# Start-up and first-FFN scheduling of the MoE weight splitting and of the first layer-norm statistics

A Trainium2 kernel in raw Bass, reviewed for correctness before it was run.

## The reference

~~~python
import numpy as np
import jax
import jax.numpy as jnp
def _softmax(x, axis=-1):
    return jax.nn.softmax(x, axis=axis)
def _gelu(x):
    return jax.nn.gelu(x, approximate=True)
def _silu(x):
    return jax.nn.silu(x)
def _sigmoid(x):
    return jax.nn.sigmoid(x)
def _layernorm(x, axis=-1, eps=1e-05):
    m = jnp.mean(x, axis=axis, keepdims=True)
    v = jnp.var(x, axis=axis, keepdims=True)
    return (x - m) / jnp.sqrt(v + eps)
def _scatter_add(tgt, idx, src, axis=0):
    return tgt.at[idx].add(src)
def _segment_sum(src, seg, n):
    return jax.ops.segment_sum(src, seg, n)
kernel_name = 'mk_macaron_d2_jaxref_r8_507706'
def setup_inputs(seed: int=0):
    np.random.seed(seed)
    _w = jnp.asarray
    def _L0_attn_setup():
        import jax, jax.numpy as jnp
        import numpy as np
        DIM = 128
        HEADS = 16
        HEAD_DIM = DIM // HEADS
        B, S = (4, 512)
        key = jax.random.key(seed)
        ks = jax.random.split(key, 8)
        sc = 1.0 / np.sqrt(DIM)
        return {'x': jax.random.normal(ks[0], (B, S, DIM), dtype=jnp.float32), 'Wq': jax.random.normal(ks[1], (DIM, DIM), dtype=jnp.float32) * sc, 'Wk': jax.random.normal(ks[2], (DIM, DIM), dtype=jnp.float32) * sc, 'Wv': jax.random.normal(ks[3], (DIM, DIM), dtype=jnp.float32) * sc, 'Wp': jax.random.normal(ks[4], (DIM, DIM), dtype=jnp.float32) * sc, 'bp': jnp.zeros((DIM,), dtype=jnp.float32), 'conv_w': jax.random.normal(ks[5], (DIM, 3), dtype=jnp.float32) * (1.0 / np.sqrt(3.0)), 'conv_b': jnp.zeros((DIM,), dtype=jnp.float32)}
    _L0_attn_in = _L0_attn_setup()
    def _L0_ffn_setup():
        import jax, jax.numpy as jnp
        import numpy as np
        B, S, H, F, G = (8, 256, 128, 512, 128)
        EPS = 1e-05
        def _dequant(q, scales, g):
            K, N = q.shape
            w = (q.astype(jnp.float32) - 128.0).reshape(K // g, g, N) * scales[:, None, :]
            return w.reshape(K, N)
        key = jax.random.key(seed)
        ks = jax.random.split(key, 8)
        x = jax.random.normal(ks[0], (B, S, H), dtype=jnp.float32)
        ln_gamma = jnp.ones((H,), jnp.float32)
        ln_beta = jnp.zeros((H,), jnp.float32)
        fc1_q = jax.random.randint(ks[1], (H, F), 0, 32, dtype=jnp.int32)
        fc2_q = jax.random.randint(ks[2], (F, H), 0, 32, dtype=jnp.int32)
        fc1_scales = jax.random.uniform(ks[3], (H // G, F), jnp.float32) * 0.02 + 0.001
        fc2_scales = jax.random.uniform(ks[4], (F // G, H), jnp.float32) * 0.02 + 0.001
        fc1_bias = jax.random.normal(ks[5], (F,), jnp.float32) * 0.02
        fc2_bias = jax.random.normal(ks[6], (H,), jnp.float32) * 0.02
        return {'x': x, 'ln_gamma': ln_gamma, 'ln_beta': ln_beta, 'fc1_q': fc1_q, 'fc1_scales': fc1_scales, 'fc1_bias': fc1_bias, 'fc2_q': fc2_q, 'fc2_scales': fc2_scales, 'fc2_bias': fc2_bias}
    _L0_ffn_in = _L0_ffn_setup()
    def _L1_attn_setup():
        import jax, jax.numpy as jnp
        import numpy as np
        N_HEAD = 16
        ROPE_BASE = 10000.0
        def _rotate_half(t):
            d = t.shape[-1] // 2
            return jnp.concatenate([-t[..., d:], t[..., :d]], axis=-1)
        def _rope_cos_sin(T, D, dtype):
            half = D // 2
            theta = 1.0 / ROPE_BASE ** (jnp.arange(half, dtype=dtype) / half)
            pos = jnp.arange(T, dtype=dtype)
            freqs = pos[:, None] * theta[None, :]
            cos = jnp.repeat(jnp.cos(freqs), 2, axis=-1)
            sin = jnp.repeat(jnp.sin(freqs), 2, axis=-1)
            return (cos, sin)
        key = jax.random.key(seed)
        k1, k2, k3 = jax.random.split(key, 3)
        B, T, C = (2, 256, 128)
        x = jax.random.normal(k1, (B, T, C), dtype=jnp.float32)
        w_qkv = jax.random.normal(k2, (C, 3 * C), dtype=jnp.float32) * C ** (-0.5)
        w_proj = jax.random.normal(k3, (C, C), dtype=jnp.float32) * C ** (-0.5)
        return {'x': x, 'w_qkv': w_qkv, 'w_proj': w_proj}
    _L1_attn_in = _L1_attn_setup()
    def _L1_ffn_setup():
        import jax, jax.numpy as jnp
        import numpy as np
        B, S, D = (4, 256, 128)
        E = 16
        K = 2
        F = 64
        FS = 256
        key = jax.random.key(seed)
        ks = jax.random.split(key, 9)
        s = 0.02
        return {'hidden_states': jax.random.normal(ks[0], (B, S, D), jnp.float32), 'router_w': jax.random.normal(ks[1], (E, D), jnp.float32) * s, 'Wg': jax.random.normal(ks[2], (E, D, F), jnp.float32) * s, 'Wu': jax.random.normal(ks[3], (E, D, F), jnp.float32) * s, 'Wd': jax.random.normal(ks[4], (E, F, D), jnp.float32) * s, 'Sg': jax.random.normal(ks[5], (D, FS), jnp.float32) * s, 'Su': jax.random.normal(ks[6], (D, FS), jnp.float32) * s, 'Sd': jax.random.normal(ks[7], (FS, D), jnp.float32) * s, 'shared_gate_w': jax.random.normal(ks[8], (D, 1), jnp.float32) * s}
    _L1_ffn_in = _L1_ffn_setup()
    _d = {'L0_attn_x': _L0_attn_in['x'], 'L0_attn_Wq': _L0_attn_in['Wq'], 'L0_attn_Wk': _L0_attn_in['Wk'], 'L0_attn_Wv': _L0_attn_in['Wv'], 'L0_attn_Wp': _L0_attn_in['Wp'], 'L0_attn_bp': _L0_attn_in['bp'], 'L0_attn_conv_w': _L0_attn_in['conv_w'], 'L0_attn_conv_b': _L0_attn_in['conv_b'], 'L0_ffn_ln_gamma': _L0_ffn_in['ln_gamma'], 'L0_ffn_ln_beta': _L0_ffn_in['ln_beta'], 'L0_ffn_fc1_q': _L0_ffn_in['fc1_q'], 'L0_ffn_fc1_scales': _L0_ffn_in['fc1_scales'], 'L0_ffn_fc1_bias': _L0_ffn_in['fc1_bias'], 'L0_ffn_fc2_q': _L0_ffn_in['fc2_q'], 'L0_ffn_fc2_scales': _L0_ffn_in['fc2_scales'], 'L0_ffn_fc2_bias': _L0_ffn_in['fc2_bias'], 'L1_attn_w_qkv': _L1_attn_in['w_qkv'], 'L1_attn_w_proj': _L1_attn_in['w_proj'], 'L1_ffn_router_w': _L1_ffn_in['router_w'], 'L1_ffn_Wg': _L1_ffn_in['Wg'], 'L1_ffn_Wu': _L1_ffn_in['Wu'], 'L1_ffn_Wd': _L1_ffn_in['Wd'], 'L1_ffn_Sg': _L1_ffn_in['Sg'], 'L1_ffn_Su': _L1_ffn_in['Su'], 'L1_ffn_Sd': _L1_ffn_in['Sd'], 'L1_ffn_shared_gate_w': _L1_ffn_in['shared_gate_w']}
    _x0 = _d['L0_attn_x']
    _d['L0_attn_x'] = jax.random.normal(jax.random.fold_in(jax.random.key(seed), 1), (2, 1024, 128), dtype=_x0.dtype)
    del _x0
    return _d
def reference(L0_attn_x, L0_attn_Wq, L0_attn_Wk, L0_attn_Wv, L0_attn_Wp, L0_attn_bp, L0_attn_conv_w, L0_attn_conv_b, L0_ffn_ln_gamma, L0_ffn_ln_beta, L0_ffn_fc1_q, L0_ffn_fc1_scales, L0_ffn_fc1_bias, L0_ffn_fc2_q, L0_ffn_fc2_scales, L0_ffn_fc2_bias, L1_attn_w_qkv, L1_attn_w_proj, L1_ffn_router_w, L1_ffn_Wg, L1_ffn_Wu, L1_ffn_Wd, L1_ffn_Sg, L1_ffn_Su, L1_ffn_Sd, L1_ffn_shared_gate_w):
    def _L0_attn_ref(x, Wq, Wk, Wv, Wp, bp, conv_w, conv_b):
        import jax, jax.numpy as jnp
        import numpy as np
        DIM = 128
        HEADS = 16
        HEAD_DIM = DIM // HEADS
        B, S = (4, 512)
        b, s, d = x.shape
        def split_heads(t):
            return t.reshape(b, s, HEADS, HEAD_DIM).transpose(0, 2, 1, 3)
        q = split_heads(x @ Wq.T)
        k = split_heads(x @ Wk.T)
        v = split_heads(x @ Wv.T)
        q = jax.nn.elu(q) + 1.0
        k = jax.nn.elu(k) + 1.0
        kv_state = jnp.einsum('bhnd,bhne->bhde', k, v)
        k_state = k.sum(axis=2)
        attn_out = jnp.einsum('bhnd,bhde->bhne', q, kv_state)
        denom = jnp.maximum(jnp.einsum('bhnd,bhd->bhn', q, k_state), 1e-06)[..., None]
        attn_out = (attn_out / denom).transpose(0, 2, 1, 3).reshape(b, s, d)
        xp = jnp.pad(x, ((0, 0), (1, 1), (0, 0)))
        local = xp[:, :-2, :] * conv_w[:, 0] + xp[:, 1:-1, :] * conv_w[:, 1] + xp[:, 2:, :] * conv_w[:, 2] + conv_b
        return (attn_out + local) @ Wp.T + bp
    def _L0_ffn_ref(x, ln_gamma, ln_beta, fc1_q, fc1_scales, fc1_bias, fc2_q, fc2_scales, fc2_bias):
        import jax, jax.numpy as jnp
        import numpy as np
        B, S, H, F, G = (8, 256, 128, 512, 128)
        EPS = 1e-05
        def _dequant(q, scales, g):
            K, N = q.shape
            w = (q.astype(jnp.float32) - 128.0).reshape(K // g, g, N) * scales[:, None, :]
            return w.reshape(K, N)
        residual = x
        mu = jnp.mean(x, axis=-1, keepdims=True)
        var = jnp.mean(jnp.square(x - mu), axis=-1, keepdims=True)
        h = (x - mu) * jax.lax.rsqrt(var + EPS) * ln_gamma + ln_beta
        hf = h.reshape(-1, H)
        w1 = _dequant(fc1_q, fc1_scales, G)
        y = hf @ w1 + fc1_bias
        y = jax.nn.silu(y)
        w2 = _dequant(fc2_q, fc2_scales, G)
        z = y @ w2 + fc2_bias
        return residual + 0.5 * z.reshape(residual.shape)
    def _L1_attn_ref(x, w_qkv, w_proj):
        import jax, jax.numpy as jnp
        import numpy as np
        N_HEAD = 16
        ROPE_BASE = 10000.0
        def _rotate_half(t):
            d = t.shape[-1] // 2
            return jnp.concatenate([-t[..., d:], t[..., :d]], axis=-1)
        def _rope_cos_sin(T, D, dtype):
            half = D // 2
            theta = 1.0 / ROPE_BASE ** (jnp.arange(half, dtype=dtype) / half)
            pos = jnp.arange(T, dtype=dtype)
            freqs = pos[:, None] * theta[None, :]
            cos = jnp.repeat(jnp.cos(freqs), 2, axis=-1)
            sin = jnp.repeat(jnp.sin(freqs), 2, axis=-1)
            return (cos, sin)
        B, T, C = x.shape
        H = N_HEAD
        D = C // H
        scale = D ** (-0.5)
        qkv = x @ w_qkv
        q, k, v = jnp.split(qkv, 3, axis=-1)
        to_heads = lambda t: t.reshape(B, T, H, D).transpose(0, 2, 1, 3)
        q, k, v = (to_heads(q), to_heads(k), to_heads(v))
        cos, sin = _rope_cos_sin(T, D, x.dtype)
        q = q * cos + _rotate_half(q) * sin
        k = k * cos + _rotate_half(k) * sin
        att = jnp.einsum('bhtd,bhsd->bhts', q, k) * scale
        causal = jnp.tril(jnp.ones((T, T), dtype=bool))
        att = jnp.where(causal, att, jnp.finfo(att.dtype).min)
        att = jax.nn.softmax(att, axis=-1)
        y = jnp.einsum('bhts,bhsd->bhtd', att, v)
        y = y.transpose(0, 2, 1, 3).reshape(B, T, C)
        return y @ w_proj
    def _L1_ffn_ref(hidden_states, router_w, Wg, Wu, Wd, Sg, Su, Sd, shared_gate_w):
        import jax, jax.numpy as jnp
        import numpy as np
        B, S, D = (4, 256, 128)
        E = 16
        K = 2
        F = 64
        FS = 256
        b, s, d = hidden_states.shape
        x = hidden_states.reshape(-1, d)
        T = x.shape[0]
        logits = jnp.einsum('td,ed->te', x.astype(jnp.float32), router_w.astype(jnp.float32))
        probs = jax.nn.softmax(logits, axis=-1)
        top_w, top_i = jax.lax.top_k(probs, K)
        top_w = top_w / jnp.sum(top_w, axis=-1, keepdims=True)
        top_w = top_w.astype(x.dtype)
        dense_w = jnp.zeros((T, E), x.dtype).at[jnp.arange(T)[:, None], top_i].add(top_w)
        def body(acc, params):
            wg, wu, wd, cw = params
            h = jax.nn.silu(x @ wg) * (x @ wu)
            return (acc + cw[:, None] * (h @ wd), None)
        expert_out, _ = jax.lax.scan(body, jnp.zeros_like(x), (Wg, Wu, Wd, dense_w.T))
        shared = jax.nn.silu(x @ Sg) * (x @ Su) @ Sd
        shared = jax.nn.sigmoid(x @ shared_gate_w) * shared
        out = expert_out + shared
        return out.reshape(b, s, d)
    x = L0_attn_x
    x = x + 0.5 * _L0_ffn_ref(_layernorm(x, axis=-1), L0_ffn_ln_gamma, L0_ffn_ln_beta, L0_ffn_fc1_q, L0_ffn_fc1_scales, L0_ffn_fc1_bias, L0_ffn_fc2_q, L0_ffn_fc2_scales, L0_ffn_fc2_bias)
    x = x + _L0_attn_ref(_layernorm(x, axis=-1), L0_attn_Wq, L0_attn_Wk, L0_attn_Wv, L0_attn_Wp, L0_attn_bp, L0_attn_conv_w, L0_attn_conv_b)
    x = x + 0.5 * _L0_ffn_ref(_layernorm(x, axis=-1), L0_ffn_ln_gamma, L0_ffn_ln_beta, L0_ffn_fc1_q, L0_ffn_fc1_scales, L0_ffn_fc1_bias, L0_ffn_fc2_q, L0_ffn_fc2_scales, L0_ffn_fc2_bias)
    x = x + 0.5 * _L1_ffn_ref(_layernorm(x, axis=-1), L1_ffn_router_w, L1_ffn_Wg, L1_ffn_Wu, L1_ffn_Wd, L1_ffn_Sg, L1_ffn_Su, L1_ffn_Sd, L1_ffn_shared_gate_w)
    x = x + _L1_attn_ref(_layernorm(x, axis=-1), L1_attn_w_qkv, L1_attn_w_proj)
    x = x + 0.5 * _L1_ffn_ref(_layernorm(x, axis=-1), L1_ffn_router_w, L1_ffn_Wg, L1_ffn_Wu, L1_ffn_Wd, L1_ffn_Sg, L1_ffn_Su, L1_ffn_Sd, L1_ffn_shared_gate_w)
    return x
_drawn_inputs = setup_inputs
def setup_inputs(seed=0):
    import zlib
    import numpy as np
    out = dict(_drawn_inputs(seed))
    spreads = {'L0_attn_bp': (0.0, 0.696),
     'L0_attn_conv_b': (0.0, 0.326),
     'L0_ffn_ln_gamma': (1.0, 0.2),
     'L0_ffn_ln_beta': (0.0, 0.1)}
    factors = {'L0_attn_Wq': 5.612,
     'L0_attn_Wv': 4.074,
     'L0_ffn_fc1_bias': 8.0,
     'L0_ffn_fc2_bias': 8.0,
     'L1_attn_w_qkv': 8.0,
     'L1_attn_w_proj': 8.0,
     'L1_ffn_router_w': 8.0,
     'L1_ffn_Wg': 8.0,
     'L1_ffn_Wu': 8.0,
     'L1_ffn_Wd': 8.0,
     'L1_ffn_Sg': 8.0,
     'L1_ffn_Su': 8.0,
     'L1_ffn_Sd': 8.0,
     'L1_ffn_shared_gate_w': 8.0}
    for name, (base, spread) in spreads.items():
        noise = np.random.default_rng([zlib.crc32(name.encode()), seed]).standard_normal(out[name].shape)
        drawn = base * np.exp(spread * noise) if base else spread * noise
        out[name] = jnp.asarray(drawn.astype(out[name].dtype))
    for name, factor in factors.items():
        out[name] = (out[name] * factor).astype(out[name].dtype)
    return out
~~~

## The kernel before

This version passed the check below.

Parts that the change does not touch are left out, as marked.

~~~python
import concourse.bass as bass
from concourse import mybir
from contextlib import ExitStack
F32 = mybir.dt.float32
F32R = mybir.dt.float32r
BF16 = mybir.dt.bfloat16
I32 = mybir.dt.int32
U32 = mybir.dt.uint32
ALU = mybir.AluOpType
ACT = mybir.ActivationFunctionType
AX = mybir.AxisListType
P = 128
D = 128
B, S = 2, 1024
TILES = B * S // P
CT = 4
CW = CT * P
NC = TILES // CT
H, HD = 16, 8
F = 512
FB = F // P
E_, FE, FS = 16, 64, 256
NU = E_ * FE // P + FS // P
NR = E_ + 1
EPS = 1e-5
TB = S // P
G, GH = 4, 4
SL = 32
SCALE = HD ** -0.5
FFN0, LIN, FFN1, MOE0, CAUSAL, MOE1 = range(6)
FFNS = (FFN0, FFN1)
MOES = (MOE0, MOE1)
W_Q, W_KV, W_QKV, W_R, W_END = 0, 128, 384, 768, 786
C_ID, C_MA, C_MB, C_BM, C_HS, C_IO, C_COS, C_SIN, C_SEL = 0, 128, 256, 384, 512, 528, 544, 608, 672
C_END = C_SEL + NU * P
S_S1, S_B1, S_GA, S_BE, S_CW, S_CB, S_END = 0, 4, 8, 9, 10, 13, 14
R_B2, R_BP, R_S2, R_END = 0, 128, 256, 768
B_BLOCKS = [(c, j) for c in range(2) for j in range(4 * c + 4)]
A_BLOCKS = [(3, 0), (2, 0), (1, 0), (0, 0), (4, 0), (5, 0), (6, 0), (7, 0), (7, 1), (6, 1), (5, 1), (4, 1)]
NBLK = len(B_BLOCKS)
BLOCK_ORDER = (("score", 0), ("max", 0), ("score", 1), ("mask", 0), ("mask", 1), ("max", 1), ("score", 2),
               ("mask", 2), ("max", 2), ("sums", None), ("score", 3), ("mask", 3), ("max", 3))
S_DEEP, A_DEEP = 3, 3
STEPS = B * G
def schedule():
# ... lines 46 to 56 left out
    for s in range(-1, STEPS + 1):
# ... lines 58 to 62 left out
        if 0 <= s < STEPS:
            for c, k in ((0, 4), (1, 12)):
# ... lines 65 to 70 left out
                if s % G == G - 1:
# ... lines 72 to 74 left out
                    put("dve", s, k + 7, "update", 4 * CAUSAL + 2 * (s // G) + c)
    put("dve", -1, 5, "norm", 19)
    for L, k in ((18, 2), (19, 8)):
        for engine in ("pe", "act", "dve"):
# ... lines 79 to 89 left out
    for L, k in ((20, 7), (21, 10)):
        put("dve", 4, k, "moments", L)
        put("pool", 4, k, "norm", L)
        put("dve", 4, k + 2, "norm", L)
    for engine in ("pe", "act", "dve"):
        put(engine, 7, 2, "ln", 20)
# ... lines 96 to 102 left out
HOOKS = schedule()
def early():
# ... lines 105 to 107 left out
    c2 = 2 * NU
    put("dve", c2 + 2, "norm", 16)
    put("dve", c2 + 3, "moments", 17)
    put("dve", c2 + 6, "norm", 17)
    for engine in ("pe", "act", "dve"):
        put(engine, c2 + 3, "ln", 16)
# ... lines 114 to 126 left out
EARLY = early()
def macaron(nc, x_in, wa_in, wp_in, gw_in, uw_in, dw_in, q1_in, q2_in, small_in, rows_in, const_in, out):
    ctx = ExitStack()
    with ctx:
        def sb(name, shape, dt=F32):
            return ctx.enter_context(nc.sbuf_tensor(name, shape, dt))
        def sem(name):
            return ctx.enter_context(nc.semaphore(name))
# ... lines 135 to 149 left out
        stg = late[:, :].rearrange("p (r h n) -> p r h n", r=2, h=2 * H)
        gh = sb("gh", [P, NU * P], F32R)
        gl = sb("gl", [P, NU * P], F32R)
        vh = sb("vh", [P, NU * P], F32R)
        vl = sb("vl", [P, NU * P], F32R)
        dw = sb("dw", [P, NU, D])
        small = sb("small", [P, S_END])
# ... lines 157 to 166 left out
        rope = sb("rope", [P, 2, TB, HD])
        sel = sb("sel", [3 * NR, NU, P], BF16)
        VX = 2 * TB * H * (HD + 1)
        arena = sb("arena", [P, 2 * GH * CW + VX])
# ... lines 171 to 173 left out
        su = work[:, 6 * CW:8 * CW].rearrange("p (r n) -> p r n", r=2)
        w2 = work[:, 5 * CW:6 * CW].rearrange("p (k d) -> p k d", k=FB)
        o = CW
        qkv1 = work[:, o:o + 6 * D].rearrange("p (r n) -> p r n", r=2); o += 6 * D
# ... lines 178 to 184 left out
        assert o <= 8 * CW
        lg = sb("lg", [P, CT, NR + 1])
        m8 = sb("m8", [P, CT, 8])
        ix = sb("ix", [P, CT, 8], U32)
# ... lines 189 to 192 left out
        oh = sb("oh", [P, 2, CT, E_])
        cw = sb("cw", [P, CT, NR])
        cr = sb("cr", [P, 2, CT, NR])
        cs = sb("cs", [P, CT, 3, NR], BF16)
        cwt = sb("cwt", [3 * NR, 2, CW], BF16)
        qta = sb("qta", [P, G + 2, S], F32R)
        kt = sb("kt", [P, G + 2, S], F32R)
# ... lines 200 to 202 left out
        raw_a = arena[:, 0:W_END]
        raw_c = arena[:, 1024:1024 + C_END]
        raw_g = arena[:, 3072:3072 + NU * P]
        raw_u = arena[:, 4352:4352 + NU * P]
        rows = arena[:, 5632:5632 + R_END]
        raw_q = work[:, 0:2 * F].bitcast(I32).rearrange("p (a n) -> p a n", a=2)
        w1f = work[:, 2 * F:3 * F]
        PADS = S + 2
# ... lines 211 to 230 left out
        bank = [ctx.enter_context(nc.psum_tensor(f"bank{i}", [P, CW], F32)) for i in range(8)]
        T, ACC = bank[0], bank[7]
        x_loaded = [sem(f"x_loaded{c}") for c in range(NC)]
        q_loaded, small_loaded, a_loaded = sem("q_loaded"), sem("small_loaded"), sem("a_loaded")
        c_loaded, g_loaded = sem("c_loaded"), sem("g_loaded")
        dw_loaded, stored = sem("dw_loaded"), sem("stored")
        rows_ready, borders = sem("rows_ready"), sem("borders")
        ident_ready = sem("ident_ready")
        wl_ready = sem("wl_ready")
        consts, w1_ready, w1_hi, w2_ready, prep = (
            sem("consts"), sem("w1_ready"), sem("w1_hi"), sem("w2_ready"), sem("prep"))
        hi_ready = sem("hi_ready")
        stats_ready, rstd_ready, norm_ready, xadd_ready = (
            sem("stats_ready"), sem("rstd_ready"), sem("norm_ready"), sem("xadd_ready"))
# ... lines 245 to 269 left out
        def acc_done(L):
            p, c = divmod(L, 4)
            if p in FFNS:
                return down_done, FB * (L - 4 * p + 1) + (NC * FB if p == FFN1 else 0)
            if p in MOES:
                return down_done, 2 * NC * FB + NU * (c + 1) + (NC * NU if p == MOE1 else 0)
            return acc_ready, c + 1 + (NC if p == CAUSAL else 0)
        def stg_done(n):
# ... lines 278 to 295 left out
        def _(sp):
            xv = x_in.rearrange("(t p) d -> p t d", p=P)
            ov = out.rearrange("b (t p) d -> p b t d", p=P)
            for c in range(NC):
                sp.dma_start(x[:, c * CT:(c + 1) * CT, :], xv[:, c * CT:(c + 1) * CT, :]).then_inc(x_loaded[c], 16)
                if c == 0:
                    sp.dma_start(raw_q[:, 0, :], q1_in).then_inc(q_loaded, 16)
                    sp.dma_start(raw_q[:, 1, :], q2_in).then_inc(q_loaded, 16)
            sp.dma_start(raw_g, gw_in).then_inc(g_loaded, 16)
            sp.dma_start(raw_u, uw_in).then_inc(g_loaded, 16)
            sp.dma_start(dw[:, :, :].rearrange("p u d -> p (u d)"), dw_in).then_inc(dw_loaded, 16)
            for c in range(NC):
# ... lines 308 to 312 left out
        def _(pool):
# ... lines 314 to 400 left out
            pool.wait_ge(c_loaded, 16)
            pool.tensor_copy(identb[:, :], raw_c[:, C_ID:C_ID + P])
            pool.memset(mask_qk[:, 0:CW - P], 0.0)
            pool.tensor_copy(mask_qk[:, CW - P:], raw_c[:, C_MA:C_MA + P])
            pool.tensor_copy(mask_kq[:, :], raw_c[:, C_MB:C_MB + P])
            pool.tensor_copy(bmask[:, :], raw_c[:, C_BM:C_BM + P + H])
            pool.tensor_copy(iota[:, :], raw_c[:, C_IO:C_IO + E_])
            pool.tensor_copy(rope[:, :, :, :], raw_c[:, C_COS:C_COS + 2 * TB * HD]
                             .rearrange("p (a t d) -> p a t d", a=2, t=TB)).then_inc(consts, 1)
            rstd(2)
            xadd(1)
            pool.wait_ge(hi_ready, 1)
            pool.tensor_tensor(wl[:, :], raw_a, wh[:, :].bitcast(F32), ALU.subtract).then_inc(wl_ready, 1)
            rstd(3)
# ... lines 415 to 437 left out
            for s in range(-1, STEPS):
                for k in range(NBLK):
                    for todo in HOOKS.get(("pool", s, k), []):
# ... lines 441 to 443 left out
                        if todo[0] == "alone":
                            alone(*todo[1:])
                        if todo[0] == "norm":
                            rstd(todo[1])
                            pool.wait_ge(rstd_ready, todo[1] + 1)
# ... lines 449 to 451 left out
        def _(act):
            chain = [0]
            def link(ins):
                chain[0] += 1
                ins.then_inc(ach, 1)
                act.wait_ge(ach, chain[0])
            act.dma_start(small[:, :], small_in).then_inc(small_loaded, 16)
            act.dma_start(rows, rows_in.to_broadcast([P, R_END])).then_inc(small_loaded, 16)
            act.dma_start(raw_c, const_in).then_inc(c_loaded, 16)
            act.dma_start(raw_a, wa_in).then_inc(a_loaded, 16)
            act.dma_start(wp[:, :, :].rearrange("p a n -> p (a n)"), wp_in).then_inc(a_loaded, 16)
            def ln(L):
                p, c = divmod(L, 4)
                act.wait_ge(ln_t, L + 1)
                if L >= 1:
                    act.wait_ge(split_ready, L)
                dst = ft[:, :]
                if p == LIN:
                    dst = uf[:, c // 2, 1 + (c % 2) * CW:1 + (c % 2 + 1) * CW]
                    act.wait_ge(prep, 2)
                    act.wait_ge(consts, 2)
                    act.wait_ge(wl_ready, 1)
                    act.wait_ge(w2_ready, 2)
                if p in FFNS:
                    ins = act.activation(dst, T[:, :], ACT.Identity, bias=small[:, S_BE:S_BE + 1],
                                         scale=small[:, S_GA:S_GA + 1])
                else:
                    ins = act.activation(dst, T[:, :], ACT.Copy)
                ins.then_inc(ft_ready, 1)
            def residual(L):
                r, c = L % 2, L % 4
                for t in range(CT):
                    xt = x[:, c * CT + t, :]
                    ins = act.activation(xt, xt, ACT.Identity, bias=own[:, r, 1, t:t + 1],
                                         scale=own[:, r, 0, t:t + 1])
                ins.then_inc(ub_ready, 1)
            def ffn(p):
                for n in range(NC * FB):
                    k, m = n % FB, n + (16 if p == FFN1 else 0)
                    act.wait_ge(y_full, m + 1)
                    if m >= 4:
                        act.wait_ge(down_done, m - 3)
                    act.activation(hbuf[:, m % 4, :], bank[1 + m % 4][:, :], ACT.Silu,
                                   bias=small[:, S_B1 + k:S_B1 + k + 1],
                                   scale=small[:, S_S1 + k:S_S1 + k + 1]).then_inc(h_ready, 1)
                    if k == 1:
                        ln(4 * p + n // FB + 1)
                    if k == 2 and n // FB < NC - 1:
                        residual(4 * p + n // FB + 1)
                if p == FFN1:
                    route(0)
            def features(dst_r, dst_e, src):
                act.activation(dst_r, src, ACT.Relu)
                return act.activation(dst_e, src, ACT.Exp)
            def q_features(b, c):
                act.wait_ge(q_full, 2 * b + c + 1)
                if b:
                    act.wait_ge(kv_ready, 3 + c)
                features(relu[:, c, :], expo[:, c, :], lin_bank(b, c)[:, :]).then_inc(eq_ready, 1)
            def kv_features(b, t):
                n = 4 * b + t
                act.wait_ge(kv_full, n + 1)
                act.wait_ge(qf_ready, 2 * b + t + 1) if t < 2 else act.wait_ge(kv_ready, n - 1)
                kvp = lin_bank(b, 2 + t)[:, :].rearrange("p (t n) -> p t n", t=2)
                features(relu[:, t % 2, 0:2 * D].rearrange("p (t n) -> p t n", t=2),
                         expo[:, t % 2, 0:2 * D].rearrange("p (t n) -> p t n", t=2), kvp[:, :, 0:D])
                act.activation(vx[:, 2 * t:2 * t + 2, 0:D], kvp[:, :, D:2 * D], ACT.Copy).then_inc(ek_ready, 1)
            def linear():
                ln(5)
                q_features(0, 0)
                q_features(0, 1)
                for t in range(4):
                    kv_features(0, t)
                ln(6)
                ln(7)
                q_features(1, 0)
                q_features(1, 1)
                for t in range(4):
                    kv_features(1, t)
                ln(8)
                residual(8)
            def route(r):
                act.wait_ge(dd_ready, r + 1)
                act.activation(th[:, :, :], dd[:, :, :], ACT.Tanh, scale=0.5).then_inc(th_ready, 1)
            def weights(r):
                act.wait_ge(cw_full, r + 1)
                act.activation(cwt[:, r % 2, :], T[0:3 * NR, 0:CW // 2].bitcast(BF16), ACT.Copy)\
                    .then_inc(cwt_ready, 1)
            def moe(p):
                r0 = 4 if p == MOE1 else 0
                if p == MOE0:
                    weights(r0)
                for n in range(NC * NU):
                    c, u = divmod(n, NU)
                    m = n + (NC * NU if p == MOE1 else 0)
                    if p == MOE0:
# ... lines 548 to 552 left out
                    L = 4 * p + c + 1
# ... lines 554 to 571 left out
            def qkv_out(b, i):
                n = TB * b + i
                act.wait_ge(qkv_full, n + 1)
                if n % TB >= 2:
                    act.wait_ge(*stg_done(n - 2))
                    act.wait_ge(v_ready, n - 1)
                act.activation(qkv[b][:, n % 2, :], T[:, 0:3 * D], ACT.Copy).then_inc(qkv_ready, 1)
            def parts(b, i, which):
                n = 2 * (TB * b + i) + which
                act.wait_ge(kt_full, n + 1)
                act.activation((kt, qta)[which][:, 2 * b:2 * b + G, i * P:(i + 1) * P],
                               T[:, :].rearrange("p (g t) -> p g t", g=G), ACT.Copy).then_inc(kt_ready, 1)
            def maxima(s, half):
                act.wait_ge(mx_full, 2 * s + half + 1)
                act.activation(qtb[:, s % 2, tok(half)], T[:, :], ACT.Copy).then_inc(qtb_ready, 1)
            def alone(s, half, h):
                b, g = divmod(s, G)
                r = slice(h * SL, (h + 1) * SL)
                if h == 0:
# ... lines 591 to 593 left out
                    if s >= 2:
                        act.wait_ge(b_full, ((s - 2) * NBLK + (12 if half else 8)) * GH)
                act.activation(kz(s, h, half)[r, :], kt[r, slot(b, g), tok(half)].bitcast(F32), ACT.Copy)\
                    .then_inc(kz_ready[s], 1)
            def causal():
# ... lines 599 to 611 left out
                                act.wait_ge(b_full, n + 1)
                                if h == 0 and blk >= 2:
                                    act.wait_ge(pv_done, blk - 1)
                                act.activation(pb[:, blk % 2, h, 0:w], s_bank(n)[:, 0:w], ACT.Exp,
                                               scale=SCALE).then_inc(p_ready, 1)
                        for todo in HOOKS.get(("act", s, k), []):
                            if todo[0] == "ln":
                                ln(todo[1])
                            if todo[0] == "qkv":
                                qkv_out(*todo[1:])
                            if todo[0] == "parts":
                                parts(*todo[1:])
                            if todo[0] == "max":
                                maxima(*todo[1:])
                            if todo[0] == "yraw":
                                yraw(*todo[1:])
                            if todo[0] == "final":
                                final(*todo[1:])
                            if todo[0] == "alone":
                                alone(*todo[1:])
                            if todo[0] == "route":
                                route(4)
                            if todo[0] == "weights":
                                weights(4)
                yraw(STEPS - 1, 1)
                final(1, 1)
            def yraw(s, c):
                n = 2 * s + c
                act.wait_ge(pv_done, s * NBLK + (4 if c == 0 else 12))
                if n >= 2:
                    act.wait_ge(yo_full, n - 1)
                act.activation(ysb[:, n % 2, :], bank[7][:, :], ACT.Copy).then_inc(ysb_ready, 1)
            def final(b, c):
                f = 2 * b + c
                act.wait_ge(fin_full, f + 1)
                if f >= 1:
                    act.wait_ge(*acc_done(4 * CAUSAL + f - 1))
                act.activation(hbuf[:, 0, :], T[:, :], ACT.Copy).then_inc(fin_ready, 1)
            act.wait_ge(w1_ready, 1)
            act.activation(w1h[:, :], w1f[:, :], ACT.Copy).then_inc(w1_hi, 1)
            act.wait_ge(c_loaded, 16)
            act.activation(identr[:, :], raw_c[:, C_ID:C_ID + P], ACT.Copy).then_inc(ident_ready, 1)
            ln(0)
            residual(0)
            act.wait_ge(a_loaded, 32)
            act.activation(wh[:, :], raw_a, ACT.Copy).then_inc(hi_ready, 1)
            act.wait_ge(g_loaded, 32)
            act.activation(gh[:, :], raw_g, ACT.Copy).then_inc(hi_ready, 1)
            act.activation(vh[:, :], raw_u, ACT.Copy).then_inc(hi_ready, 1)
            act.activation(sel[:, :, :], raw_c[0:3 * NR, C_SEL:C_END].rearrange("p (u n) -> p u n", u=NU), ACT.Copy)\
                .then_inc(consts, 1)
            ffn(FFN0)
            linear()
            ffn(FFN1)
            moe(MOE0)
            causal()
            moe(MOE1)
        @block.vector
        def _(dve):
            chain = [0]
            def link(ins):
                chain[0] += 1
                ins.then_inc(dch, 1)
                dve.wait_ge(dch, chain[0])
            def moments(L):
                p, c = divmod(L, 4)
                r = L % 2
                if p == 0:
                    dve.wait_ge(x_loaded[c], 16)
                else:
                    dve.wait_ge(x_ready, L - 3)
                for t in range(CT):
                    ins = dve.bn_stats(stats[:, t, :], x[:, c * CT + t, :])
                link(ins)
                for t in range(CT):
                    ins = dve.bn_aggr(mv[:, r, t, :], stats[:, t, :])
                ins.then_inc(stats_ready, 1)
            def norm(L):
                p, c = divmod(L, 4)
                r = L % 2
                dve.wait_ge(rstd_ready, L + 1)
                dve.wait_ge(stats_ready, L + 1)
                if L >= 2:
                    dve.wait_ge(ln_t, L - 1)
                for t in range(CT):
                    ins = dve.tensor_scalar(hn[:, r, t, :], x[:, c * CT + t, :], mv[:, r, t, 0:1],
                                            rs[:, r, 2 if p in FFNS else 0, t:t + 1], ALU.subtract, ALU.mult)
                ins.then_inc(norm_ready, 1)
            def split(L):
                p, c = divmod(L, 4)
                dve.wait_ge(ft_ready, L + 1)
                src = ft[:, :]
                if p == LIN:
                    src = uf[:, c // 2, 1 + (c % 2) * CW:1 + (c % 2 + 1) * CW]
                if L in (20, 21):
                    dve.wait_ge(b_full, 7 * NBLK * GH)
                link(dve.tensor_copy(uh[:, tok(c)], src))
                dve.tensor_tensor(ul[:, tok(c)], src, uh[:, tok(c)].bitcast(F32), ALU.subtract)\
                    .then_inc(split_ready, 1)
            def update(L, scale, acc=ACC):
                c = L % 4
                dve.wait_ge(*acc_done(L))
                if L < 12:
                    dve.wait_ge(xadd_ready, L + 1)
                xc = x[:, c * CT:(c + 1) * CT, :]
                dve.scalar_tensor_tensor(out=xc, in0=acc[:, :].rearrange("p (t d) -> p t d", t=CT), scalar=scale,
                                         in1=xc, op0=ALU.mult, op1=ALU.add).then_inc(x_ready, 1)
            def ffn(p):
                for c in range(NC):
                    L = 4 * p + c
                    split(L + 1)
                    norm(L + 2)
                    if L + 1 == 4 * MOE0:
                        route(0)
                    update(L, 0.25)
                    if L + 1 == 4 * MOE0:
                        weigh(0)
                    moments(L + 3)
                    if p == FFN0 and c < 2:
                        hi, lo, raw = ((gh, gl, raw_g), (vh, vl, raw_u))[c]
                        dve.wait_ge(hi_ready, c + 2)
                        dve.tensor_tensor(lo[:, :], raw, hi[:, :].bitcast(F32), ALU.subtract).then_inc(prep, 1)
                    if p == FFN0 and c == 2:
                        dve.wait_ge(prep, 2)
                        dve.wait_ge(wl_ready, 1)
                        dve.wait_ge(consts, 2)
                        dve.memset(uf[:, :, 0:1], 0.0)
                        dve.memset(uf[:, :, S + 1:S + 2], 0.0)
                        dve.memset(vx[:, :, D:D + 1], 1.0).then_inc(borders, 1)
            def q_map(b, c):
                dve.wait_ge(eq_ready, 2 * b + c + 1)
                dve.scalar_tensor_tensor(out=qf[:, tok(c)], in0=expo[:, c, :], scalar=1.0, in1=relu[:, c, :],
                                         op0=ALU.min, op1=ALU.add).then_inc(qf_ready, 1)
            def k_map(b, t):
                dve.wait_ge(ek_ready, 4 * b + t + 1)
                n0 = relu[:, t % 2, 0:2 * D].rearrange("p (t n) -> p t n", t=2)
                n1 = expo[:, t % 2, 0:2 * D].rearrange("p (t n) -> p t n", t=2)
                dve.scalar_tensor_tensor(out=kf[:, 2 * t:2 * t + 2, :], in0=n1, scalar=1.0, in1=n0,
                                         op0=ALU.min, op1=ALU.add).then_inc(kv_ready, 1)
            def conv(b):
                u = uf[:, b, :]
                link(dve.tensor_scalar(loc, u[:, 0:S], small[:, S_CW:S_CW + 1], small[:, S_CB:S_CB + 1],
                                       ALU.mult, ALU.add))
                for w in range(1, 3):
                    link(dve.scalar_tensor_tensor(out=loc, in0=u[:, w:w + S],
                                                  scalar=small[:, S_CW + w:S_CW + w + 1], in1=loc,
                                                  op0=ALU.mult, op1=ALU.add))
            def state(b):
                dve.wait_ge(s_full, b + 1)
                sv = lin_bank(b, 0)
                dve.tensor_tensor(kx[:, 0:P], sv[:, 0:P], bmask[:, 0:P], ALU.mult)
                dve.tensor_scalar(kx[:, P:P + H], bmask[:, P:P + H], sv[:, P:P + 1], None, ALU.mult)\
                    .then_inc(kx_ready, 1)
            def divide(b, t):
                n = 4 * b + t
                dve.wait_ge(o_full, n + 1)
                ov = lin_bank(b, 1 + t)[:, :].rearrange("p (t n) -> p t n", t=2)
                link(dve.tensor_scalar(den[:, t % 2, :, :], ov[:, :, P:P + H], 1e-6, None, ALU.max))
                link(dve.reciprocal(rden[:, t % 2, :, :], den[:, t % 2, :, :]))
                if b:
                    dve.wait_ge(yt_full, n - 3)
                for e in range(2):
                    ins = dve.tensor_tensor(
                        yt[t][:, e, :].rearrange("p (h d) -> p h d", h=H),
                        ov[:, e, 0:P].rearrange("p (h d) -> p h d", h=H),
                        rden[:, t % 2, e, :].unsqueeze(2).to_broadcast([P, H, HD]), ALU.mult)
                ins.then_inc(yt_ready, 1)
# ... lines 779 to 783 left out
            def linear():
                split(5)
                norm(6)
                q_map(0, 0)
                q_map(0, 1)
                moments(7)
                for t in range(4):
                    k_map(0, t)
                split(6)
                state(0)
                norm(7)
                conv(0)
                divide(0, 0)
# ... lines 797 to 804 left out
                add_local(0, 3)
                moments(8)
                q_map(1, 0)
                q_map(1, 1)
                update(5, 1.0)
                k_map(1, 0)
                k_map(1, 1)
                moments(9)
                k_map(1, 2)
                k_map(1, 3)
                norm(8)
                state(1)
                conv(1)
# ... lines 818 to 826 left out
                add_local(1, 3)
                norm(9)
                update(7, 1.0)
                moments(10)
            def route(r):
                dve.wait_ge(lg_full, r + 1)
# ... lines 833 to 835 left out
                dve.tensor_copy(dd[:, 1, :], lv[:, :, E_])
                dve.tensor_copy(lg[:, :, :], lv[:, :, 0:NR + 1]).then_inc(lg_ready, 1)
                dve.wait_ge(lg_ready, r + 1)
                for t in range(CT):
# ... lines 840 to 865 left out
            def moe(p):
                r0 = 4 if p == MOE1 else 0
                for n in range(NC * NU):
                    c, u = divmod(n, NU)
                    m = n + (NC * NU if p == MOE1 else 0)
                    L = 4 * p + c
# ... lines 872 to 881 left out
                    if u == 2 and L + 2 < 24 and L + 2 not in (16, 17):
                        norm(L + 2)
                    if u == 3 and L + 3 < 24 and L + 3 != 17:
                        moments(L + 3)
                    if p == MOE0:
                        tiles(n)
# ... lines 888 to 892 left out
            def tiles(n):
                for todo in EARLY.get(("dve", n), []):
                    if todo[0] == "moments":
                        moments(todo[1])
                    if todo[0] == "norm":
                        norm(todo[1])
                    if todo[0] == "ln":
                        split(todo[1])
# ... lines 901 to 965 left out
                    dve.wait_ge(stm_ready, n - 1)
                st = stm[:, half, :, :, :]
                link(dve.tensor_scalar(st[:, :, :, 3 * HD], m, -1.0, None, ALU.mult))
                dve.scalar_tensor_tensor(out=st[:, :, :, 3 * HD + 1], in0=m, scalar=-1.0,
                                         in1=st[:, :, :, 3 * HD].bitcast(F32), op0=ALU.mult, op1=ALU.subtract)\
                    .then_inc(stm_ready, 1)
            def yout(s, c):
                n = 2 * s + c
                b, g = divmod(s, G)
                dve.wait_ge(yo_full, n + 1)
                if n >= 1:
                    dve.wait_ge(y_norm, n)
                v = T[:, :].rearrange("p (t h d) -> p t h d", t=CT, h=GH)
                if b:
                    dve.wait_ge(fin_full, c + 1)
                link(dve.reciprocal(yrec, v[:, :, :, HD]))
                dst = ytok[:, c * CT:(c + 1) * CT, g * GH * HD:(g + 1) * GH * HD]
                dve.tensor_tensor(dst.rearrange("p t (h d) -> p t h d", h=GH), v[:, :, :, 0:HD],
                                  yrec.unsqueeze(3).to_broadcast([P, CT, GH, HD]), ALU.mult)\
                    .then_inc(y_norm, 1)
            def causal():
                for n in range(NC * NU, NC * NU + 4):
                    tiles(n)
                dve.wait_ge(qkv_full, TB)
                dve.memset(uh[:, 0:2 * CW].bitcast(F32), 0.0)
                dve.memset(ul[:, 0:2 * CW].bitcast(F32), 0.0).then_inc(kz_clear, 1)
                norm(18)
                moments(19)
                for s in range(-1, STEPS):
                    for k in range(NBLK):
                        if s + 1 < STEPS:
                            maxima(s + 1, k)
                        else:
                            drains(s, k)
                        for todo in HOOKS.get(("dve", s, k), []):
                            if todo[0] == "ln":
                                split(todo[1])
                            if todo[0] == "moments":
                                moments(todo[1])
                            if todo[0] == "norm":
                                norm(todo[1])
                            if todo[0] == "negate":
                                negate(*todo[1:])
                yout(STEPS - 1, 1)
                update(4 * CAUSAL + 3, 1.0, T)
                moments(22)
            dve.wait_ge(q_loaded, 32)
            dve.tensor_scalar(w1f[:, :], raw_q[:, 0, :], -128.0, None, ALU.add).then_inc(w1_ready, 1)
            moments(0)
            norm(0)
            moments(1)
            dve.wait_ge(w1_hi, 1)
            dve.tensor_tensor(w1l[:, :], w1f[:, :], w1h[:, :].bitcast(F32), ALU.subtract).then_inc(w2_ready, 1)
            dve.wait_ge(small_loaded, 32)
            dve.scalar_tensor_tensor(out=w2[:, :, :].rearrange("p k n -> p (k n)"), in0=raw_q[:, 1, :], scalar=-128.0,
                                     in1=rows[:, R_S2:R_S2 + F], op0=ALU.add, op1=ALU.mult).then_inc(w2_ready, 1)
            split(0)
            norm(1)
            moments(2)
            ffn(FFN0)
            linear()
            ffn(FFN1)
            moe(MOE0)
            causal()
            moe(MOE1)
        @block.tensor
        def _(pe):
            drain = [None]
            def t_take(drained, value):
                if drain[0]:
                    pe.wait_ge(*drain[0])
                drain[0] = (drained, value)
            def mm3(dst, ah, al, bh, bl, start=True, stop=True):
                pe.matmul(dst, ah, bl, start=start, stop=False)
                pe.matmul(dst, al, bh, start=False, stop=False)
                return pe.matmul(dst, ah, bh, start=False, stop=stop)
            def ln(L):
                pe.wait_ge(norm_ready, L + 1)
                t_take(ft_ready, L + 1)
                for t in range(CT):
                    ins = pe.transpose(T[:, t * P:(t + 1) * P], hn[:, L % 2, t, :], ident[:, :])
                ins.then_inc(ln_t, 1)
            def acc_take(L):
                if L:
                    pe.wait_ge(x_ready, L)
            def ffn(p):
                if p:
                    pe.wait_ge(mix_ready, 8)
                for n in range(NC * FB + 2):
                    if n < NC * FB:
                        c, k = divmod(n, FB)
                        m = n + (16 if p == FFN1 else 0)
                        if k == 0:
                            pe.wait_ge(split_ready, 4 * p + c + 1)
                        if n >= 4:
                            pe.wait_ge(h_ready, m - 3)
                        f = slice(k * P, (k + 1) * P)
                        mm3(bank[1 + m % 4][:, :], w1h[:, f], w1l[:, f], uh[:, tok(c)], ul[:, tok(c)])\
                            .then_inc(y_full, 1)
                        if k == 1:
                            ln(4 * p + c + 1)
                        if n == NC * FB - 1 and p == FFN1:
                            route(4 * MOE0, 0)
                    if n >= 2:
                        c, k = divmod(n - 2, FB)
                        m = n - 2 + (16 if p == FFN1 else 0)
                        if k == 0:
                            acc_take(4 * p + c)
                        pe.wait_ge(h_ready, m + 1)
                        for t in range(CT):
                            ins = pe.matmul(ACC[:, t * P:(t + 1) * P], hbuf[:, m % 4, t * P:(t + 1) * P], w2[:, k, :],
                                            start=(k == 0 and t == 0), stop=(k == FB - 1), skip_group_check=True)
                        ins.then_inc(down_done, 1)
            def q_product(b, c):
                L = 4 * LIN + 2 * b + c
# ... lines 1081 to 1128 left out
            def linear():
                pe.wait_ge(h_ready, NC * FB)
                pe.wait_ge(wl_ready, 1)
                pe.wait_ge(borders, 1)
# ... lines 1133 to 1162 left out
            def route(L, r):
# ... lines 1164 to 1166 left out
                for t in range(CT):
                    i = c * CT + t
                    ins = mm3(T[:, t * 32:t * 32 + NR + 1], uh[:, i * P:(i + 1) * P], ul[:, i * P:(i + 1) * P],
                              wh[:, W_R:W_END], wl[:, W_R:W_END])
                ins.then_inc(lg_full, 1)
            def weights(r):
                pe.wait_ge(cs_ready, r + 1)
                t_take(cwt_ready, r + 1)
                tb = T[0:3 * NR, 0:CW // 2].bitcast(BF16)
                for t in range(CT):
                    ins = pe.transpose(tb[:, t * P:(t + 1) * P], cs[:, t, :, :].rearrange("p a n -> p (a n)"),
                                       identb[:, :])
                ins.then_inc(cw_full, 1)
            def moe(p):
# ... lines 1181 to 1186 left out
                if p == MOE0:
                    pe.wait_ge(h_ready, 2 * NC * FB)
                    pe.wait_ge(prep, 2)
                    pe.wait_ge(dw_loaded, 16)
                def gate_up(n):
# ... lines 1192 to 1197 left out
                    f = slice(u * P, (u + 1) * P)
                    mm3(bank[1 + m % 2][:, :], gh[:, f], gl[:, f], uh[:, tok(c)], ul[:, tok(c)])
                    mm3(bank[3 + m % 2][:, :], vh[:, f], vl[:, f], uh[:, tok(c)], ul[:, tok(c)])
                gate_up(0)
                gate_up(1)
                if p == MOE0:
                    weights(r0)
                for n in range(NC * NU + 2):
                    if n < NC * NU:
                        c, u = divmod(n, NU)
                        m = m0 + n
                        L = 4 * p + c
# ... lines 1210 to 1213 left out
                        if u == 0:
                            pe.wait_ge(cwt_ready, r0 + c + 1)
                        pe.matmul(bank[5 + m % 2][:, :], sel[:, u, :], cwt[:, (r0 + c) % 2, :], start=True, stop=True)\
                            .then_inc(g_full, 1)
                        if u == 1 and L + 1 < 24 and L + 1 != 16:
# ... lines 1219 to 1387 left out
            pe.wait_ge(w2_ready, 2)
            ffn(FFN0)
            pe.wait_ge(consts, 2)
            linear()
            ffn(FFN1)
# ... lines 1393 to 1395 left out
def constants():
    import numpy as np
    c = np.zeros((P, C_END), np.float32)
    r = np.arange(P)
    c[:, C_ID:C_ID + P] = np.eye(P)
# ... lines 1401 to 1412 left out
    for u in range(NU):
        for f in range(P):
            e = 2 * u + f // FE if u < E_ // 2 else E_
            for part in range(3):
                c[part * NR + e, C_SEL + u * P + f] = 1.0
    return c
def kernel(**inputs):
# ... lines 1420 to 1432 left out
    arrays = {
# ... lines 1434 to 1441 left out
        "q2_in": blocks(v[f0 + "fc2_q"]),
        "small_in": cat([v[f0 + "fc1_scales"].reshape(FB, P).T, v[f0 + "fc1_bias"].reshape(FB, P).T,
                         v[f0 + "ln_gamma"][:, None], v[f0 + "ln_beta"][:, None],
                         v["L0_attn_conv_w"], v["L0_attn_conv_b"][:, None]], 1),
# ... lines 1446 to 1450 left out
    args = [nc.dram_tensor(n, a.shape, mb.dt.from_np(a.dtype), kind="ExternalInput").ap() for n, a in arrays.items()]
    out = nc.dram_tensor("y_out", (B, S, D), mb.dt.float32, kind="ExternalOutput").ap()
# ... lines 1453 to 1456 left out
~~~

## The change

The change shortens the path to the first FFN matmul. ScalarE no longer copies the MoE gate weights, up weights and selector before FFN0. It makes those copies at the fourth hidden block of chunks 0, 1 and 2, and VectorE's matching low-part subtractions move one chunk later. VectorE also takes the statistics of the first two x chunks before it waits for the quantised weights, and runs `norm(0)` after the `w1l` split.

~~~diff
--- before.py
+++ after.py
@@ -497,8 +497,17 @@
                     if k == 1:
                         ln(4 * p + n // FB + 1)
                     if k == 2 and n // FB < NC - 1:
                         residual(4 * p + n // FB + 1)
+                    if p == FFN0 and k == 3:
+                        if n // FB == 0:
+                            act.wait_ge(g_loaded, 32)
+                            act.activation(gh[:, :], raw_g, ACT.Copy).then_inc(hi_ready, 1)
+                        if n // FB == 1:
+                            act.activation(vh[:, :], raw_u, ACT.Copy).then_inc(hi_ready, 1)
+                        if n // FB == 2:
+                            act.activation(sel[:, :, :], raw_c[0:3 * NR, C_SEL:C_END]
+                                           .rearrange("p (u n) -> p u n", u=NU), ACT.Copy).then_inc(consts, 1)
                 if p == FFN1:
                     route(0)
             def features(dst_r, dst_e, src):
                 act.activation(dst_r, src, ACT.Relu)
@@ -654,13 +663,8 @@
             ln(0)
             residual(0)
             act.wait_ge(a_loaded, 32)
             act.activation(wh[:, :], raw_a, ACT.Copy).then_inc(hi_ready, 1)
-            act.wait_ge(g_loaded, 32)
-            act.activation(gh[:, :], raw_g, ACT.Copy).then_inc(hi_ready, 1)
-            act.activation(vh[:, :], raw_u, ACT.Copy).then_inc(hi_ready, 1)
-            act.activation(sel[:, :, :], raw_c[0:3 * NR, C_SEL:C_END].rearrange("p (u n) -> p u n", u=NU), ACT.Copy)\
-                .then_inc(consts, 1)
             ffn(FFN0)
             linear()
             ffn(FFN1)
             moe(MOE0)
@@ -726,11 +730,11 @@
                     update(L, 0.25)
                     if L + 1 == 4 * MOE0:
                         weigh(0)
                     moments(L + 3)
-                    if p == FFN0 and c < 2:
-                        hi, lo, raw = ((gh, gl, raw_g), (vh, vl, raw_u))[c]
-                        dve.wait_ge(hi_ready, c + 2)
+                    if p == FFN0 and c in (1, 2):
+                        hi, lo, raw = ((gh, gl, raw_g), (vh, vl, raw_u))[c - 1]
+                        dve.wait_ge(hi_ready, c + 1)
                         dve.tensor_tensor(lo[:, :], raw, hi[:, :].bitcast(F32), ALU.subtract).then_inc(prep, 1)
                     if p == FFN0 and c == 2:
                         dve.wait_ge(prep, 2)
                         dve.wait_ge(wl_ready, 1)
@@ -1008,15 +1012,15 @@
                                 negate(*todo[1:])
                 yout(STEPS - 1, 1)
                 update(4 * CAUSAL + 3, 1.0, T)
                 moments(22)
+            moments(0)
+            moments(1)
             dve.wait_ge(q_loaded, 32)
             dve.tensor_scalar(w1f[:, :], raw_q[:, 0, :], -128.0, None, ALU.add).then_inc(w1_ready, 1)
-            moments(0)
-            norm(0)
-            moments(1)
             dve.wait_ge(w1_hi, 1)
             dve.tensor_tensor(w1l[:, :], w1f[:, :], w1h[:, :].bitcast(F32), ALU.subtract).then_inc(w2_ready, 1)
+            norm(0)
             dve.wait_ge(small_loaded, 32)
             dve.scalar_tensor_tensor(out=w2[:, :, :].rearrange("p k n -> p (k n)"), in0=raw_q[:, 1, :], scalar=-128.0,
                                      in1=rows[:, R_S2:R_S2 + F], op0=ALU.add, op1=ALU.mult).then_inc(w2_ready, 1)
             split(0)
~~~

## The check

The check is the build for the chip, then a run in the instruction-level simulator with its race detector on. The run must end, and the outputs must be finite and agree with the reference within bounds. The ways it can end:

A. it passes
B. a data race: two accesses to the same memory (SBUF, PSUM or DRAM) that nothing orders, a PSUM bank conflict among them
C. a semaphore race: a wait that different increments can meet, or an increment or clear that is not ordered with a wait and can change what the wait sees
D. deadlock or hang: instructions wait on each other for ever, whether the build finds the cycle, the simulator stops, or the run times out
E. NaN or inf turns up in an output or on the way
F. wrong values: finite, but they differ from the reference by more than the check allows
G. a read of memory that was never written or still holds another tile's data, or an access out of bounds
H. the build refuses the kernel: no space, an operand or instruction that the hardware rules do not allow, or a check of the builder such as low-precision accumulation
I. the chip stops the program with an error

## The review, before the run

**Counts on the moved copies.** `hi_ready` is raised only by ScalarE: `wh` gives 1, `gh` (n = 3) gives 2, `vh` (n = 7) gives 3. VectorE now waits `hi_ready, c + 1` at c = 1 and c = 2, so 2 before `gl` and 3 before `vl`. Pool's wait for 1 still means `wh`. `consts` still gets one increment from Pool and one from the `sel` copy, and every wait shown asks for 2. `prep` still reaches 2.

**Deadlock, tail of FFN0.** ScalarE's `ln(4)` at n = 13 waits `prep, 2` and `consts, 2`.
- VectorE raises `prep` to 2 in trip c = 2, after `update(2)`, which needs `down_done` 12.
- PE reaches that at its n = 13, needing `norm_ready` 5 (VectorE's `norm(4)`, earlier in that trip) and `h_ready` 12 (ScalarE's n = 11).
- Neither needs `ln(4)`. The `sel` copy follows Silu n = 11 and waits on nothing new, so no cycle.
- At c = 1, `split(2)` already implies ScalarE's n = 5, after the `gh` copy at n = 3.

**Deadlock, start.** `moments(0)` and `moments(1)` need only x DMAs. `w1f` → `w1h` → `w1l` → `norm(0)` → PE `ln(0)` → ScalarE `ln(0)` is a straight line. ScalarE waits for `w1_ready` first, and nothing before it needs `norm(0)`.

**Arena reuse.** `raw_g`, `raw_u` and the selector part of `raw_c` are now read later. The first visible overwriters in the arena are the border memsets and `ln(4)` into `uf`. Both wait `prep, 2`, `wl_ready, 1` and `consts, 2`, which cover the late ScalarE and VectorE reads. `gh`, `vh`, `gl`, `vl` and `sel` are separate tensors that PE does not read before MOE0. The `raw_g` read still follows `g_loaded, 32`, and VectorE inherits that through `hi_ready`.

**Numerics and build.** The arithmetic, shapes and dtypes are unchanged; only the order moved. No new operand form appears.

**The `stats` buffer.** This deserves the least trust. `stats` is indexed `stats[:, t, :]` with no L parity, while `mv` has `r`. `moments(0)` issues four `bn_stats`, a `link`, then four `bn_aggr` that read `stats`; the last raises `stats_ready`. `moments(1)` now follows directly. Its only wait is `dve.wait_ge(x_loaded[c], 16)`, a DMA semaphore, and then its `bn_stats` write the same four slots. Nothing makes VectorE wait for those `bn_aggr` reads. The `link` inside `moments(1)` comes after its own writes, so it protects `mv` but not `stats`.

Before the change `norm(0)` stood between them, and its `dve.wait_ge(stats_ready, L + 1)` made the reads complete. In the visible code each other consecutive pair has such a wait:
- In `ffn`, `norm(L+2)` waits `stats_ready` L+3 before `moments(L+3)`.
- In `moe`, the norm at u = 2 precedes the moments at u = 3, except at c = 3 of MOE0, where `norm(17)` comes earlier, at n = 26.
- Between `moments(8)` and `moments(9)`, the wait for `x_ready` 6 is met by VectorE's own later `update(5)`.

The remaining question is whether the detector accepts VectorE program order for a write after a read. The Trainium skill (VectorE: DVE Perf Modes) says the pipeline drain is not a data-visibility fence and reports stale same-engine reads after writes. It does not settle the reverse direction.

The kernel is written as if that direction also needs a semaphore. `yout` waits on VectorE's own `y_norm` before rewriting `yrec`, and the border memsets wait on `prep`, which in the visible code only VectorE raises. No visible same-engine reuse in the old version goes without a completed wait. In-order simulation would still give right values, so a failure here would be a race report, not a numeric one.

Chances: A 0.33, B 0.58, C 0.02, D 0.03, E 0.01, F 0.01, G 0.01, H 0.005, I 0.005.

Forecast: B

## The result

The version failed with a data race.

~~~text
RaceCondition: Single-core race (core 0)
WRITE(stats) without proper synchronization with prior op READ(stats) which is DVE instruction #5, but this WRITE is only synchronized with DVE instructions through #4.
Prior Instruction I-2316 : DVE BNStatsAggregate wait:S[dve_chain]>=1 out=[dt.float32@mv_set:[[16, 128], [1, 2]]] in=[dt.float32@stats_set:[[24, 128], [1, 6]]] 
Current Instruction I-2321 : DVE BNStats wait:S[x_loaded1]>=16 out=[dt.float32@stats_set:[[24, 128], [1, 6]]] in=[dt.float32@x_set+512:[[2048, 128], [1, 128]]] 
~~~

## The repair

A later version passed the same check. Against the failing version:

~~~diff
--- before.py
+++ after.py
@@ -678,18 +678,20 @@
                 ins.then_inc(dch, 1)
                 dve.wait_ge(dch, chain[0])
             def moments(L):
                 p, c = divmod(L, 4)
                 r = L % 2
                 if p == 0:
                     dve.wait_ge(x_loaded[c], 16)
                 else:
                     dve.wait_ge(x_ready, L - 3)
+                if L >= 1:
+                    dve.wait_ge(stats_ready, L)
                 for t in range(CT):
                     ins = dve.bn_stats(stats[:, t, :], x[:, c * CT + t, :])
                 link(ins)
                 for t in range(CT):
                     ins = dve.bn_aggr(mv[:, r, t, :], stats[:, t, :])
                 ins.then_inc(stats_ready, 1)
             def norm(L):
                 p, c = divmod(L, 4)
                 r = L % 2
~~~

## Why

The fault is a write-after-read on `stats` between two VectorE calls that the change made adjacent.

`moments(L)` does two things. Four `dve.bn_stats(stats[:, t, :], ...)` write the four slots of `stats`. Then, after `link(ins)`, four `dve.bn_aggr(mv[:, r, t, :], stats[:, t, :])` read them. `mv` has the parity index `r = L % 2`; `stats` has none, so every L uses the same four slots.

In the failing version VectorE's program begins with `moments(0)` and then `moments(1)`. With each wait attached to the instruction after it, as the tool prints them, the count is:

- #1 to #4 are the `bn_stats` of `moments(0)`. `link` puts the first `dch` increment on #4 and waits for 1.
- #5 to #8 are its `bn_aggr`. #5 reads slot t = 0. #8 carries the increment of `stats_ready`.
- #9 is the first `bn_stats` of `moments(1)`. It writes slot t = 0 and waits only for `x_loaded[1]`.

The message matches line by line. The prior instruction is a `BNStatsAggregate` with `wait:S[dve_chain]>=1`, named as DVE instruction #5. The current one is a `BNStats` with `wait:S[x_loaded1]>=16`, reading `x_set+512`; that offset is tile `c * CT + t` = 4 times 128, so c = 1 and t = 0. Its output is `stats_set` with no offset, the slot that #5 reads. The last VectorE completion that VectorE had waited for was #4, through `link`; hence "only synchronized with DVE instructions through #4". That DMA semaphore says nothing about #5.

Before the change `norm(0)` stood between the two calls. Its `dve.wait_ge(stats_ready, L + 1)` waits for the increment on the last `bn_aggr` of `moments(0)`, which also covers the three before it. That wait guards `norm`'s read of `mv`, and it protected `stats` as a side effect. Moving `norm(0)` below the `w1l` split took it away.

The repair adds, in `moments`:

`if L >= 1:`
`dve.wait_ge(stats_ready, L)`

In the code shown, `stats_ready` rises once per `moments` call, on the last `bn_aggr`. A value of L therefore means that the reads of calls 0 to L − 1 are complete. For L = 1 the wait is met by #8, which precedes it on the same engine and does not depend on it, so it cannot hang there. This is a true completion wait on the conflicting reads. It cures the missing order and does not merely quiet the checker. It also places the protection where the buffer is reused, so later reordering of `norm` no longer matters for `stats`. For the pairs that already had a `norm` between them it adds nothing new.

The repair is that one guarded wait, and the later version passed. The moved `gh`, `vh` and `sel` copies, the shift of `gl` and `vl` to c = 1 and 2, the wait `hi_ready, c + 1` and the new place of `norm(0)` all stayed in the passing version. Apart from the new place of `norm(0)`, which took the old protection away, they are not part of the fault.

A second buffer, `stats` indexed by `r`, would also separate the two calls. That is not run. Whether the failing version's values would have been right is not shown, since the run stopped at the race.

## On a chip

Nothing shown settles it. Each slot is rewritten four VectorE instructions after its read, on an in-order queue, so harm looks unlikely. The Trainium skill (VectorE: DVE Perf Modes) measures stale same-engine reads after writes when no semaphore stands between, and says nothing about a write overtaking an earlier read.

## The review in hindsight

The review named the cause and the letter. The deciding step was "`stats` is indexed `stats[:, t, :]` with no L parity, while `mv` has `r`", joined with the finding that the only wait of `moments(1)` is on a DMA semaphore. It then saw that the removed protection was `norm(0)`'s own `stats_ready` wait. The message confirms the race on `stats` and the lone wait on `x_loaded1`; the part about `norm(0)` follows from the code and fits the pass of the version before.

What it left open was whether the checker accepts program order on one engine for a write after a read. It leaned on the kernel's habit of waiting on VectorE's own semaphores, such as `y_norm` before `yrec` is rewritten. The run settles the point for this VectorE pair: the checker does not accept it.

One small slip changed nothing. The review says that the `link` in `moments(1)` "protects `mv` but not `stats`". That `link` makes the new `bn_aggr` wait for the new `bn_stats`, so it does protect a hazard on `stats`, the read after the write. It only comes too late for the write after the read. `mv` needed no protection between these two calls, because they use different `r` slots.

Its closing of the moved ScalarE copies and the shifted counts is borne out, since all of these remain in the version that passed.

## What to carry to other kernels

When a change moves a call out from between two others, list the waits inside the moved call and ask which buffers they protected by the way. For every reused scratch buffer, and first for those without a parity index, find the wait that makes the last reads complete before the next writes. Here the race detector did not accept program order on one engine, and the wait on the load's semaphore said nothing about VectorE's own earlier reads. Put the wait next to the reuse, as the repaired `moments` does, so that moving a neighbouring call does not take it away; a counted wait must still be rechecked if the counted calls change order.
